# A change to a kernel

A Trainium2 kernel in raw Bass. Each change is traced through the code before it is run; then its result is given, and at the end why.

## The inputs

From the reference program:

~~~python
kernel_name = 'mk_prb_d1_jaxref_r8_417d11'
~~~

The reference program's inputs, by name, type and shape:

~~~text
L0_attn_x: float32 [32, 256, 128]
L0_attn_Wq: float32 [1024, 128]
L0_attn_Wk: float32 [1024, 128]
L0_attn_Wv: float32 [1024, 128]
L0_attn_Wg: float32 [8, 128]
L0_attn_bg: float32 [8]
L0_attn_Wdl: float32 [96, 128]
L0_attn_Lparam: float32 [8, 12]
L0_attn_Wo: float32 [128, 1024]
L0_attn_ln_g: float32 [128]
L0_attn_ln_b: float32 [128]
L0_ffn_rms_w: float32 [128]
L0_ffn_gate_w: float32 [8, 128]
L0_ffn_W1: float32 [8, 128, 512]
L0_ffn_b1: float32 [8, 512]
L0_ffn_W2: float32 [8, 512, 128]
L0_ffn_b2: float32 [8, 128]
~~~

## The kernel

This version passes the check below. Parts that the changes do not touch are left out, as marked.

~~~python
from contextlib import ExitStack
import concourse.bass as bass
import numpy as np
from concourse import mybir
ALU = mybir.AluOpType
ACT = mybir.ActivationFunctionType
F32 = mybir.dt.float32
F32R = mybir.dt.float32r
I32 = mybir.dt.int32
U32 = mybir.dt.uint32
BF16 = mybir.dt.bfloat16
AX_X = mybir.AxisListType.X
P = 128
NB, T, D = 32, 256, 128
H = 8
LV = 9
TW = 4
NP3 = 3
HG = 4
VR = NP3 * TW * LV
CR = NP3 * HG * LV
KR = VR + TW
LW = T - TW + P
NT = NB * T // P
E, F = 8, 512
FT = F // P
# ... lines 27 to 29 left out
VC = H * LV
# ... lines 31 to 36 left out
ST = NT + E
GRP = 4
NG = NT // GRP
CONSTS = 8
NS = 4
def bf16_bits(a):
    return (np.ascontiguousarray(a, np.float32).view(np.uint32) >> 16).astype(np.uint16)
def level_constants():
    d = np.arange(TW)[:, None] - (np.arange(LW)[None, :] - (T - TW))
    lvl = np.where(d <= 0, 0, np.floor(np.log2(np.maximum(d, 1))).astype(int) + 1)
    m = np.zeros((KR, LW), np.float32)
    for p in range(NP3):
# ... lines 49 to 52 left out
    own = np.zeros((VR, T), np.float32)
    for r in range(VR):
        own[r] = np.arange(T) % TW == (r // LV) % TW
    causal = np.zeros((TW, H, T), np.float32)
    for q in range(TW):
        causal[q, :, q::TW] = BIG
    rep = np.zeros((CR, HG, VR), np.float32)
    for p in range(NP3):
        for h in range(HG):
            for q in range(TW):
                for l in range(LV):
                    rep[(p * HG + h) * LV + l, h, (p * TW + q) * LV + l] = 1
    return {
        "c_level": bf16_bits(m), "c_own": own, "c_causal": bf16_bits(causal.reshape(TW, H * T)),
# ... lines 67 to 73 stand in the diff
    ctx = ExitStack()
    with ctx:
        def sb(name, shape, dt=F32):
            return ctx.enter_context(nc.sbuf_tensor(name, shape, dt))
        def psum(name, shape):
            return ctx.enter_context(nc.psum_tensor(name, shape, F32))
        def sem(name):
            return ctx.enter_context(nc.semaphore(name))
        level = sb("level", [KR, LW], BF16)
        own = sb("own", [VR, T])
        rep = sb("rep", [CR, HG, VR], BF16)
        ident = sb("ident", [P, P])
        before = sb("before", [P, P], BF16)
        allones = sb("allones", [P, P], BF16)
# ... lines 88 to 94 stand in the diff
        idle0 = sb("idle0", [1, 1])
        idle = sb("idle", [1, 1])
        wlog = sb("wlog", [P, 2 * VC])
        wlog_p = sb("wlog_p", [P, 2, 2 * VC], F32R)
        zbias = sb("zbias", [VC, 2])
        lng = sb("lng", [P, D])
        lnb = sb("lnb", [P, D])
        wstage = sb("wstage", [P, 4, H * D])
        w1 = wstage[:].rearrange("p a b -> p (a b)").rearrange("p (e f) -> p e f", e=E)
        w2 = sb("w2", [P, E, FT, D])
        m_p = sb("m_p", [P, 2, H, D], F32R)
# ... lines 106 to 112 stand in the diff
        dev = sb("dev", [P, NT])
        lnv = sb("lnv", [P, NT])
        rstd = sb("rstd", [P, NT])
        msq = sb("msq", [P, NT])
# ... lines 117 to 123 stand in the diff
        slotst = sb("slotst", [P, 4], U32)
        got = sb("got", [P, 4, D])
        base = sb("base", [P, 2, 4, D])
        xnb = sb("xnb", [P, 2, D])
        xT_p = sb("xT_p", [P, 2, 2, T], F32R)
# ... lines 129 to 137 left out
        p3 = sb("p3", [VC, NP3, T], BF16)
# ... lines 139 to 148 left out
        y = sb("y", [P, 2, D])
        eflat = expo[:].rearrange("p k h t -> p (k h t)")
        aflat = att[:].rearrange("p k h t -> p (k h t)")
        squares = eflat
        stageT = [aflat[:, 512 * k:512 * k + 512] for k in range(2)]
# ... lines 154 to 167 stand in the diff
        sc = psum("sc", [P, 2, 4, P])
        acc = psum("acc", [P, 4, D])
        arg_bank = [arg[:, k].rearrange("p h t -> p (h t)") for k in range(2)]
        ybank = [acc[:, 2, :], misc[:, 2, 0:D]]
        def staggered(stages, eng):
            low, high = -3, ST + 1
            start, end = NS, (ST - NS) // NS * NS
            def step(k, q, static):
                for off, stage_ in stages:
                    if not static or 0 <= k + off < ST:
                        stage_(k + off, (q + off) % NS)
            for k in range(low, start):
                step(k, k % NS, True)
            with eng.Fori(start // NS, end // NS) as i:
                for q in range(NS):
                    step(NS * i + q, q, False)
            for k in range(end, high):
                step(k, k % NS, True)
        def rounds_of(b):
            if b is None:
                return PREPARE
            if isinstance(b, int) and b == NB - 1:
                return [r for r in BESIDE if r[0] == "U"]
            if isinstance(b, int) and b == NB - 2:
# ... lines 192 to 195 left out
        def count_before(b, full, prepare, short):
            if b is None:
                return 0
            return full * b + (prepare - (short if isinstance(b, int) and b == NB - 1 else 0))
# ... lines 200 to 203 left out
        def bank(b, r):
            shift = 2 if isinstance(b, int) and b == NB - 1 else 0
            return rounds_of(b).index(r) % BANKS if b is None else (len(PREPARE) - shift + rounds_of(b).index(r)) % BANKS
        assert len(BESIDE) % BANKS == 0
        w_in = sem("w_in")
        gate_in = sem("gate_in")
        wlog_in = sem("wlog_in")
        w2_in = sem("w2_in")
        wstage_in = sem("wstage_in")
        base_in0 = sem("base_in0")
        base_in1 = sem("base_in1")
# ... lines 215 to 221 stand in the diff
        ssq_done = sem("ssq_done")
        rstd_step = sem("rstd_step")
        rstd_done = sem("rstd_done")
        xn_done = sem("xn_done")
        rr_step = sem("rr_step")
# ... lines 227 to 243 left out
        w1_ready = sem("w1_ready")
# ... lines 245 to 265 left out
        orstd_done = sem("orstd_done")
        y_done = sem("y_done")
        y_step = sem("y_step")
        scored = sem("scored")
        res_done = sem("res_done")
# ... lines 271 to 283 stand in the diff
        row_out = [sem(f"row_out{q}") for q in range(4)]
        xs_in = [sem(f"xs_in{q}") for q in range(NS)]
        y_out = [sem(f"y_out{q}") for q in range(NS)]
        got_in = [sem(f"got_in{q}") for q in range(4)]
        base_in, base_out = [base_in0, base_in1], [base_out0, base_out1]
        x_dram = a["x"].rearrange("(n p) d -> p n d", p=P)
        out_dram = out.rearrange("(n p) d -> p n d", p=P)
        rows_dram = nc.dram_tensor("rows_by_slot", (ST * P, XW), F32, kind="Internal").ap()
        y_dram = nc.dram_tensor("y_by_slot", (ST * P, D), F32, kind="Internal").ap()
# ... lines 293 to 298 left out
        def _(sp):
            def chunk(c):
                sp.dma_start(xn_all[:, c * XC:(c + 1) * XC, 0:D], x_dram[:, c * XC:(c + 1) * XC, :]).then_inc(x_in[c], 16)
            def flat(t):
                names = " ".join("abcd"[:len(t.shape) - 1])
                return t[:] if len(t.shape) == 2 else t[:].rearrange(f"p {names} -> p ({names})")
            chunk(0)
            chunk(1)
            for dst, name in ((ident, "c_ident"), (gate, "gate"), (rmsw, "rmsw")):
                sp.dma_start(dst[:], a[name]).then_inc(gate_in, 16)
            sp.dma_start(wstage[:], a["w4"].rearrange("k p d -> p k d")).then_inc(wstage_in, 16)
            for dst, name in ((wlog, "wlog"), (zbias, "zbias")):
# ... lines 311 to 319 stand in the diff
            sp.dma_start(flat(w2), a["w2"]).then_inc(w2_in, 16)
            def load_base(b, k, half):
                for n in range(2):
                    if half and n == 1:
                        sp.dma_start(base[:, k, 2:4, :], out_dram[:, bass.ds(2 * b - NB, 2), :]).then_inc(base_in[k], 16)
                    elif half:
                        sp.dma_start(base[:, k, 0:2, :], x_dram[:, bass.ds(2 * b, 2), :]).then_inc(base_in[k], 16)
                    else:
                        sp.dma_start(base[:, k, n:n + 1, :], x_dram[:, bass.ds(2 * b + n, 1), :]).then_inc(base_in[k], 16)
            def store(b, i, k, half):
                if half:
                    sp.wait_ge(res_done, 2 * b - (NB - 2))
                    sp.dma_start(out_dram[:, bass.ds(2 * b, 2), :], base[:, k, 0:2, :]).then_inc(base_out[k], 16)
                    sp.dma_start(out_dram[:, bass.ds(2 * b - NB, 2), :], base[:, k, 2:4, :]).then_inc(base_out[k], 16)
                else:
                    sp.wait_ge(y_step, 3 * b + 3)
                    for n in range(2):
                        sp.dma_start(out_dram[:, bass.ds(2 * b + n, 1), :], base[:, k, n:n + 1, :]).then_inc(base_out[k], 16)
                sp.wait_ge(base_out[k], 32 * i + 32)
            def value_rows(c):
                for p in range(NP3):
                    sp.wait_ge(part_step, 5 * c + (2, 4, 5)[p])
                    for g in range(2):
                        n = HG * LV
                        sp.dma_start(vparts[p * n:(p + 1) * n, g, :], p3[g * n:(g + 1) * n, p, :]).then_inc(vrows, 16)
            load_base(0, 0, False)
            load_base(1, 1, False)
            sp.wait_ge(mn_full, 4)
            sp.dma_start(flat(wstage), a["w1"]).then_inc(w1_in, 16)
            sp.wait_ge(zero_set, 1)
            sp.dma_start(rows_tiles, rowst[:, 0:1, :].broadcast_to([P, ST, XW])).then_inc(zeroed, 16)
# ... lines 351 to 357 left out
            with sp.Fori(1, HALF // 2 - 1) as i:
# ... lines 359 to 362 left out
            for q in range(4):
                sp.wait_ge(row_out[q], 16 * HALF)
            sp.wait_ge(av_done, 3 * HALF)
            for q in range(NS):
                sp.dma_start(xs[:, q, :], rows_tiles[:, q, :]).then_inc(xs_in[q], 16)
            for q in range(NS):
                sp.wait_ge(xf_done, q + 1)
                sp.dma_start(xs[:, q, :], rows_tiles[:, NS + q, :]).then_inc(xs_in[q], 16)
            def exchange(k, q, last):
                sp.wait_ge(yx_done, k + 1)
                sp.dma_start(y_tiles[:, bass.ds(k, 1), :], yb[:, q:q + 1, :]).then_inc(y_out[q], 16)
                if not last:
                    sp.wait_ge(xf_done, k + (NS + 1))
                    sp.dma_start(xs[:, q:q + 1, :], rows_tiles[:, bass.ds(k + 2 * NS, 1), :]).then_inc(xs_in[q], 16)
            with sp.Fori(0, ST // NS - 2) as i:
                for q in range(NS):
                    exchange(NS * i + q, q, False)
            for k in range(ST - 2 * NS, ST):
                exchange(k, k % NS, True)
            body(HALF, HALF // 2, 0, False, True)
            body(HALF + 1, HALF // 2, 1, True, True)
            with sp.Fori(HALF // 2 + 1, NB // 2 - 1) as i:
# ... lines 385 to 390 left out
        def _(pe):
            def three_passes(dst, lhs, rhs):
                nc.tensor.matmul(dst, lhs(0), rhs(0), start=True, stop=False)
                nc.tensor.matmul(dst, lhs(0), rhs(1), start=False, stop=False)
                return nc.tensor.matmul(dst, lhs(1), rhs(0), start=False, stop=True)
            def mn_products():
                pe.wait_ge(wstage_in, 16)
                for k in range(4):
                    src = 2 * (k // 2)
                    for q in range(4):
                        h = 4 * (k % 2) + q
                        dst = (sc[:, k % 2] if k < 2 else misc[:, k - 1, :].rearrange("p (h d) -> p h d", d=D))[:, q]
                        mm = nc.tensor.matmul(dst, wstage[:, src, h * D:(h + 1) * D], wstage[:, src + 1, h * D:(h + 1) * D],
                                              start=True, stop=True)
                    mm.then_inc(mn_full, 1)
            def router(c):
                groups = range(c * NG // 4, (c + 1) * NG // 4)
                pe.wait_ge(xn_done, c + 1)
                for j in groups:
                    for n in range(GRP):
                        mm = nc.tensor.transpose(arg_bank[j % 2][:, n * P:(n + 1) * P], xn_all[:, j * GRP + n, 0:D], ident[:])
                    mm.then_inc(turned, 1)
# ... lines 413 to 415 left out
            def logit_group(j):
                pe.wait_ge(unturned, j + 1)
                for n in range(GRP):
                    at = (j * GRP + n) * E
                    mm = nc.tensor.matmul(acc[:].rearrange("p a d -> p (a d)")[:, at:at + E], stageT[j % 2][:, n * P:(n + 1) * P], gate[:],
                                          start=True, stop=True, skip_group_check=True)
                mm.then_inc(logit_full, 1)
            def ranks():
                pe.wait_ge(onehot_done, 1)
                nc.tensor.matmul(arg_bank[0], before[:], onehot, start=True, stop=True)
                nc.tensor.matmul(arg_bank[1], allones[:], onehot, start=True, stop=True).then_inc(rank_full, 1)
# ... lines 427 to 429 left out
            def r_turn(b, r, c):
                pe.wait_ge(xnb_done, c + 1)
                free_bank(b, r)
                for n in range(2):
                    mm = nc.tensor.transpose(misc[:, bank(b, r), n * P:(n + 1) * P], xnb[:, n], ident[:])
                mm.then_inc(misc_full, 1)
            def r_logits(b, r, k, turn):
                pe.wait_ge(misc_used, nth(b, turn) + 1)
                free_bank(b, r)
                for g in range(2):
                    mm = three_passes(misc[0:VC, bank(b, r), g * T:(g + 1) * T], lambda p: wlog_p[:, p, g * VC:(g + 1) * VC],
                                      lambda p: xT_p[:, k, p, :])
                mm.then_inc(misc_full, 1)
            def r_z(b, k, part):
                for n in part:
                    r = f"Z{n}"
                    free_bank(b, r)
                    for q in range(2):
                        mm = three_passes(misc[:, bank(b, r), q * T:(q + 1) * T], lambda p: m_p[:, p, 2 * n + q, :],
                                          lambda p: xT_p[:, k, p, :])
                    mm.then_inc(misc_full, 1)
            def r_u(b, k, part):
                for n in part:
# ... lines 453 to 455 left out
                    three_passes(misc[:, bank(b, r), :], lambda p: xT_p[:, k, p, ks * P:(ks + 1) * P],
                                 lambda p: n_p[:, p, half * 512:(half + 1) * 512]).then_inc(misc_full, 1)
            def r_gt(b, c):
                pe.wait_ge(scan_done, c + 1)
                free_bank(b, "GT")
                for n in range(2):
                    mm = nc.tensor.transpose(misc[:, bank(b, "GT"), n * VC:(n + 1) * VC], gsum[:, n * P:(n + 1) * P], ident[0:VC, 0:VC])
                mm.then_inc(misc_full, 1)
            def r_v(b, c, n):
                r = f"V{n}"
                pe.wait_ge(vrows, NP3 * 2 * 16 * c + NP3 * 2 * 16)
                free_bank(b, r)
                for q in range(2):
                    h = 2 * n + q
                    mm = nc.tensor.matmul(misc[0:VR, bank(b, r), q * T:(q + 1) * T], rep[:, h % HG, :], vparts[:, h // HG, :],
                                          start=True, stop=True)
                mm.then_inc(misc_full, 1)
            def arguments(b, k, n, first):
# ... lines 474 to 478 left out
                for j in range(P // TW):
                    t = qt * P + j * TW
                    w = T - TW - (t - ks * P)
                    mm = nc.tensor.matmul(arg[:, j // 16, :, (j % 16) * TW:(j % 16 + 1) * TW], level[:, w:w + P],
                                          val[:, :, t:t + TW], start=(j % 16 == 0), stop=True, skip_group_check=True)
                mm.then_inc(arg_full, 1)
            def scores(b, k, n, first, halves=(0, 1)):
                ks, qt = UNITS[n]
                for half in halves:
# ... lines 488 to 491 left out
                    three_passes(sc[:, half], lambda p: xT_p[:, k, p, ks * P:(ks + 1) * P],
                                 lambda p: z_p[:, p, 4 * half:4 * half + 4, qt * P:(qt + 1) * P]).then_inc(s_full, 1)
            def weigh(b, n, first, heads=range(H)):
# ... lines 495 to 500 left out
                for h in heads:
                    mm = nc.tensor.matmul(acc[:, qt, :], att[:, n, h, :], u[:, ks, h * D:(h + 1) * D],
                                          start=(h == 0 and n < 2), stop=(h == H - 1 and n != 1))
                if H - 1 in heads:
                    mm.then_inc(av_done, 1)
            def body(b, k, first=False, left=NB, seam=False):
# ... lines 507 to 535 left out
                weigh(b, 1, first, first_heads)
                if one:
                    for n in range(3):
                        r_v(b, c, n)
                weigh(b, 1, first, last_heads)
# ... lines 541 to 579 stand in the diff
            pe.wait_ge(gate_ready, 1)
            router(0)
            router(1)
            pe.wait_ge(mn_used, 4)
            r_turn(None, "T0", 0)
# ... lines 585 to 590 left out
            pe.wait_ge(w_in, W_IN)
# ... lines 592 to 612 left out
        def _(act):
            nc.scalar.preload_act_table_set("natural_log_exp_and_others")
            act.wait_ge(const_set, CONSTS)
            def high(b, r, dst, src):
                act.wait_ge(misc_full, nth(b, r) + 1)
                nc.scalar.copy(dst, src).then_inc(high_done, 1)
# ... lines 619 to 623 left out
            def spread(c):
                act.wait_ge(ssq_done, c + 1)
                t = slice(c * XC, (c + 1) * XC)
                nc.scalar.activation(lnv[:, t], dev[:, t], ACT.Ln, bias=consts[:, 0:1], scale=1.0 / D).then_inc(rstd_step, 1)
                act.wait_ge(rstd_step, c + 1)
                nc.scalar.activation(rstd[:, t], lnv[:, t], ACT.Exp, scale=-0.5).then_inc(rstd_done, 1)
            def turned_out(c, part=range(NG // 4)):
                for j in (c * NG // 4 + n for n in part):
# ... lines 632 to 634 left out
                    nc.scalar.copy(stageT[j % 2], arg_bank[j % 2]).then_inc(unturned, 1)
            def turn(b, r, k):
                high(b, r, xT_p[:, k, 0, :], misc[:, bank(b, r), 0:T])
            def logits(b, r):
                act.wait_ge(misc_full, nth(b, r) + 1)
                for g in range(2):
                    nc.scalar.activation(zz[:, g, :], misc[0:VC, bank(b, r), g * T:(g + 1) * T], ACT.Identity,
                                         bias=zbias[:, g:g + 1]).then_inc(zz_done, 1)
            def softlog(b, r, c):
# ... lines 644 to 646 left out
                nc.scalar.activation(na[:], na[:], ACT.Ln, bias=consts[0:VC, 1:2]).then_inc(l1_done, 1)
            def loglam(c):
                act.wait_ge(sp_done, c + 1)
                nc.scalar.activation(lnlam[:], zz[:, 0, :], ACT.Ln, bias=consts[0:VC, 2:3]).then_inc(lnlam_done, 1)
            def z_out(b, part):
                for n in part:
                    high(b, f"Z{n}", z_p[:, 0, 2 * n:2 * n + 2, :], misc[:, bank(b, f"Z{n}"), :].rearrange("p (h t) -> p h t", h=2))
            def exps(b, k, n, first):
# ... lines 655 to 659 left out
                for h in range(H):
                    ins = nc.scalar.activation(expo[:, m, h, :].rearrange("p (a c) -> p a c", a=2), arg[:, :, h, :], ACT.Exp,
                                               bias=negG[:, k, ks, h:h + 1])
                ins.then_inc(exp_done, 1)
            def out_rstd(b):
                act.wait_ge(ostat_done, b + 1)
                nc.scalar.activation(orstd[:], odev[:], ACT.Ln, bias=consts[:, 0:1], scale=1.0 / D).then_inc(olog_done, 1)
                act.wait_ge(olog_done, b + 1)
                nc.scalar.activation(orstd[:], orstd[:], ACT.Exp, scale=-0.5).then_inc(orstd_done, 1)
            def body(b, k, first=False, left=NB):
# ... lines 670 to 681 left out
                    turn(b, "T", k)
                if one:
                    z_out(b, (0, 1))
                if two:
                    logits(b, "DL")
# ... lines 687 to 704 stand in the diff
            square(1)
            spread(1)
            for k in range(2):
                act.wait_ge(mn_full, 3 + k)
                nc.scalar.copy(n_p[:, 0, 512 * k:512 * k + 512], misc[:, 1 + k, :]).then_inc(n_high, 1)
# ... lines 710 to 726 left out
            nc.scalar.activation(lnv[:], msq[:], ACT.Ln, bias=consts[:, 3:4], scale=1.0 / D).then_inc(rr_step, 1)
# ... lines 728 to 748 left out
        def _(dve):
            nc.vector.memset(rowst[:, 0, :], 0.0).then_inc(zero_set, 1)
            fills = [(consts[:, 0:1], 1e-5), (consts[:, 1:2], 1.0), (consts[:, 2:3], LAM_MIN), (consts[:, 3:4], 1e-6), (ones[:], 1.0),
                     (ones128[:], 1.0), (idle0[:], 0.0), (xn_all[:, :, D:XW], 0.0)]
            assert len(fills) == CONSTS
            for dst, v in fills:
                nc.vector.memset(dst, v).then_inc(const_set, 1)
            def col(t, c):
                return t[:, c * XC:(c + 1) * XC].rearrange("p (t a) -> p t a", a=1).broadcast_to([P, XC, D])
            def centre(c):
# ... lines 759 to 761 left out
                nc.vector.tensor_reduce(ssum[:, t], xc, AX_X, ALU.add).then_inc(chunk_step, 1)
                dve.wait_ge(chunk_step, 3 * c + 1)
                nc.vector.tensor_scalar(mean[:, t], ssum[:, t], 1.0 / D, None, ALU.mult).then_inc(chunk_step, 1)
                dve.wait_ge(chunk_step, 3 * c + 2)
                nc.vector.tensor_tensor(xc, xc, col(mean, c), ALU.subtract).then_inc(chunk_step, 1)
            def deviation(c):
                dve.wait_ge(sq_done, c + 1)
                nc.vector.tensor_reduce(dev[:, c * XC:(c + 1) * XC], squares.rearrange("p (t d) -> p t d", d=D), AX_X,
                                        ALU.add).then_inc(ssq_done, 1)
            def scale(c):
                xc = xn_all[:, c * XC:(c + 1) * XC, 0:D]
                dve.wait_ge(rstd_done, c + 1)
                nc.vector.tensor_tensor(xc, xc, col(rstd, c), ALU.mult).then_inc(xn_done, 1)
            def split_weights():
# ... lines 776 to 779 left out
                for k in range(2):
                    dve.wait_ge(mn_full, 1 + k)
                    hi, lo = m_p[:, 0, 4 * k:4 * k + 4, :], m_p[:, 1, 4 * k:4 * k + 4, :]
                    nc.vector.tensor_scalar(hi, sc[:, k], float(D) ** -0.5, None, ALU.mult).then_inc(mn_step, 1)
                    dve.wait_ge(mn_step, k + 1)
                    nc.vector.scalar_tensor_tensor(out=lo, in0=sc[:, k], scalar=float(D) ** -0.5, in1=as_f32(hi), op0=ALU.mult,
                                                   op1=ALU.subtract).then_inc(mn_used, 1)
                for k in range(2):
                    dve.wait_ge(n_high, k + 1)
                    at = slice(512 * k, 512 * k + 512)
                    nc.vector.tensor_tensor(n_p[:, 1, at], misc[:, 1 + k, :], as_f32(n_p[:, 0, at]), ALU.subtract).then_inc(mn_used, 1)
            def low(b, r, dst, src, hi):
                dve.wait_ge(high_done, nth_cut(b, r) + 1)
                nc.vector.tensor_tensor(dst, src, as_f32(hi), ALU.subtract).then_inc(misc_used, 1)
            def turn(b, r, k):
                low(b, r, xT_p[:, k, 1, :], misc[:, bank(b, r), 0:T], xT_p[:, k, 0, :])
            def z_out(b, part):
                for n in part:
                    low(b, f"Z{n}", z_p[:, 1, 2 * n:2 * n + 2, :], misc[:, bank(b, f"Z{n}"), :].rearrange("p (h t) -> p h t", h=2),
                        z_p[:, 0, 2 * n:2 * n + 2, :])
            def u_out(b, part):
                for n in part:
                    dve.wait_ge(misc_full, nth(b, f"U{n}") + 1)
                    nc.vector.tensor_copy(u[:, n // 2, (n % 2) * 512:(n % 2 + 1) * 512], misc[:, bank(b, f"U{n}"), :]).then_inc(misc_used, 1)
            def minus_abs(c):
                dve.wait_ge(zz_done, 2 * c + 2)
                nc.vector.scalar_tensor_tensor(out=na[:], in0=zz[:], scalar=-1.0, in1=zz[:], op0=ALU.mult, op1=ALU.min).then_inc(misc_used, 1)
            def softplus_scan(c):
                dve.wait_ge(l1_done, c + 1)
                nc.vector.scalar_tensor_tensor(out=zz[:], in0=zz[:], scalar=0.0, in1=na[:], op0=ALU.max, op1=ALU.add).then_inc(sp_done, 1)
                dve.wait_ge(sp_done, c + 1)
                nc.vector.tensor_tensor_scan(gsum[:], ones[:], zz[:, 1, :], 0.0, ALU.mult, ALU.subtract).then_inc(scan_done, 1)
            def parts(c, first=False):
                dve.wait_ge(lnlam_done, c + 1)
                dve.wait_ge(scan_done, c + 1)
                nc.vector.tensor_tensor(v32[:], lnlam[:], gsum[:], ALU.add).then_inc(part_step, 1)
                if not first:
                    dve.wait_ge(vrows, NP3 * 2 * 16 * c)
# ... lines 818 to 825 left out
            def gates_out(b, k):
                dve.wait_ge(misc_full, nth(b, "GT") + 1)
                src = misc[:, bank(b, "GT"), 0:2 * VC].rearrange("p (a h l) -> p a h l", a=2, l=LV)[:, :, :, 0]
                nc.vector.tensor_scalar(negG[:, k], src, -1.0, None, ALU.mult).then_inc(misc_used, 1)
            def values_out(b, part=range(4)):
                for n in part:
                    r = f"V{n}"
                    dve.wait_ge(misc_full, nth(b, r) + 1)
                    nc.vector.tensor_tensor(val[0:VR, 2 * n:2 * n + 2, :], misc[0:VR, bank(b, r), :].rearrange("p (h t) -> p h t", h=2),
                                            own[:].rearrange("p (a t) -> p a t", a=1).broadcast_to([VR, 2, T]), ALU.mult).then_inc(misc_used, 1)
            def products(b, k, n, first, halves=(0, 1)):
# ... lines 837 to 841 left out
                for half in halves:
                    dve.wait_ge(s_full, 6 * b + (2 * n + half + 1))
                    nc.vector.tensor_tensor(att[:, n, 4 * half:4 * half + 4, :], sc[:, half], expo[:, m, 4 * half:4 * half + 4, :],
                                            ALU.mult).then_inc(mult_done, 1)
            def moments(st, total, diff, mu, dv, done, c):
                nc.vector.tensor_tensor(diff[:], st[:, :, 1], st[:, :, 4], ALU.subtract).then_inc(done, 1)
                nc.vector.tensor_tensor(total[:], st[:, :, 1:3], st[:, :, 4:6], ALU.add).then_inc(done, 1)
                dve.wait_ge(done, c + 2)
                nc.vector.tensor_tensor(diff[:], diff[:], diff[:], ALU.mult).then_inc(done, 1)
                nc.vector.tensor_scalar(mu[:], total[:, :, 0], 0.5, None, ALU.mult).then_inc(done, 1)
                dve.wait_ge(done, c + 4)
                return nc.vector.scalar_tensor_tensor(out=dv[:], in0=diff[:], scalar=D / 4.0, in1=total[:, :, 1], op0=ALU.mult, op1=ALU.add)
            def statistics(b):
                dve.wait_ge(av_done, 3 * b + 3)
                nc.vector.tensor_tensor(o[:], acc[:, 0:2, :], xn_all[:, bass.ds(2 * b, 2), 0:D], ALU.add).then_inc(ln_step, 1)
# ... lines 857 to 861 left out
            def normalise(b):
                if not (isinstance(b, int) and b == 0):
                    dve.wait_ge(y_step, 3 * b)
                dve.wait_ge(orstd_done, b + 1)
                nc.vector.tensor_scalar(y[:, 0, :], o[:, 0, :], omean[:, 0:1], orstd[:, 0:1], ALU.subtract, ALU.mult).then_inc(ln_step, 1)
                nc.vector.tensor_scalar(y[:, 1, :], o[:, 1, :], omean[:, 1:2], orstd[:, 1:2], ALU.subtract, ALU.mult).then_inc(y_done, 1)
# ... lines 868 to 897 left out
            def sort():
                count = [0]
                def then(ins):
                    count[0] += 1
                    ins.then_inc(sort_step, 1)
                    dve.wait_ge(sort_step, count[0])
                def te(x):
                    return x.rearrange("p (t e) -> p t e", e=E)
                def over_e(col):
                    return col.rearrange("p (t a) -> p t a", a=1).broadcast_to([P, NT, E])
                def over_t(row, n=NT):
                    return row.rearrange("p (a e) -> p a e", a=1).broadcast_to([P, n, E])
# ... lines 910 to 914 left out
                rms = xn_all[:, :, C_RMS:C_RMS + 1].broadcast_to([P, NT, E])
                then(nc.vector.tensor_tensor(te(logit), te(acc[:].rearrange("p a d -> p (a d)")), rms, ALU.mult))
                then(nc.vector.tensor_reduce(top, te(logit), AX_X, ALU.max))
                then(nc.vector.tensor_tensor(te(gap), te(logit), over_e(top), ALU.subtract))
                then(nc.vector.tensor_scalar(low, gap, 0.0, float(E), ALU.is_lt, ALU.mult))
                then(nc.vector.tensor_tensor(te(low), te(low), over_t(eid[:]), ALU.add))
                then(nc.vector.tensor_reduce(expert, te(low), AX_X, ALU.min))
                then(nc.vector.tensor_tensor(te(oh), over_t(eid[:]), over_e(expert), ALU.is_equal))
                nc.vector.tensor_copy(onehot, oh).then_inc(onehot_done, 1)
                dve.wait_ge(score_exp, 1)
                then(nc.vector.tensor_reduce(top, te(gap), AX_X, ALU.add))
                then(nc.vector.reciprocal(xn_all[:, :, C_SCORE], top))
                yield
                dve.wait_ge(rank_full, 1)
                then(nc.vector.tensor_copy(pos, arg_bank[1]))
                for e in range(E):
                    ins = nc.vector.tensor_tensor_scan(te(carry)[:, :, e], ones128[:, 0:NT], te(pos)[:, :, e], 0.0, ALU.mult, ALU.add)
                    if e < E - 1:
                        ins.then_inc(sort_step, 1)
                        count[0] += 1
                then(ins)
                nc.vector.tensor_copy(total, te(carry)[:, NT - 1, :]).then_inc(sort_step, 1)
                count[0] += 1
                then(nc.vector.tensor_tensor(pos, carry, pos, ALU.subtract))
                kp = kP[:].rearrange("p (a t) -> p a t", a=1).broadcast_to([P, E, NT])
                many = total.rearrange("p (e a) -> p e a", a=1).broadcast_to([P, E, NT])
                g7 = grid[7].rearrange("p (e t) -> p e t", e=E)
                then(nc.vector.tensor_tensor(g7, many, kp, ALU.is_gt))
                then(nc.vector.tensor_reduce(tiles, g7, AX_X, ALU.add))
                then(nc.vector.tensor_tensor_scan(ends, ones128[:, 0:E], tiles, 0.0, ALU.mult, ALU.add))
                then(nc.vector.tensor_tensor(starts, ends, tiles, ALU.subtract))
                then(nc.vector.tensor_scalar(starts, starts, float(P), None, ALU.mult))
                then(nc.vector.tensor_tensor(te(pos), te(pos), over_t(starts), ALU.add))
                then(nc.vector.tensor_tensor(pos, pos, arg_bank[0], ALU.add))
                then(nc.vector.tensor_tensor(pos, pos, oh, ALU.mult))
                then(nc.vector.tensor_reduce(expert, te(pos), AX_X, ALU.add))
                then(nc.vector.tensor_copy(slot[:], expert))
                tg = tgrid.rearrange("p (t e) -> p t e", e=E)
                tid = tileid[:].rearrange("p (t a) -> p t a", a=1).broadcast_to([P, ST, E])
# ... lines 954 to 960 stand in the diff
                    dve.wait_ge(xs_in[q], 16 * ((k - q) // NS) + 16 if isinstance(k, int) else 4 * (k - q) + 16)
# ... lines 962 to 982 stand in the diff
            scale(0)
            deviation(1)
            scale(1)
            centre(2)
# ... lines 987 to 999 left out
            nc.vector.tensor_tensor(msq[:], dev[:], rstd[:], ALU.mult).then_inc(rr_step, 1)
            dve.wait_ge(rr_step, 1)
            nc.vector.tensor_tensor(msq[:], msq[:], rstd[:], ALU.mult).then_inc(rr_step, 1)
            dve.wait_ge(w_in, W_IN)
# ... lines 1004 to 1023 left out
        def _(pool):
            def pair(t):
                return t[:].rearrange("p (a d) -> p a d", a=1).broadcast_to([P, 2, D])
            def stage_x(b):
                nc.gpsimd.tensor_copy(xnb[:], xn_all[:, bass.ds(2 * b, 2), 0:D]).then_inc(xnb_done, 1)
            def carry_wait():
                nc.gpsimd.tensor_tensor(idle[:], idle0[:], idle0[:], ALU.add)
            def send_rows(b, first):
# ... lines 1032 to 1034 left out
                nc.gpsimd.tensor_copy(slotst[:], slot[:, bass.ds(4 * b, 4)]).then_inc(row_copy, 1)
                nc.gpsimd.tensor_copy(rowst[:], xn_all[:, bass.ds(4 * b, 4), :]).then_inc(row_copy, 1)
                pool.wait_ge(row_copy, 2 * b + 2)
                carry_wait()
                for q in range(4):
                    nc.gpsimd.indirect_dma_start(out=rows_dram, out_offset=bass.IndirectOffsetOnAxis(ap=slotst[:, q:q + 1], axis=0),
                                                 in_=rowst[:, q, :], in_offset=None).then_inc(row_out[q], 16)
            def fetch_rows(b):
                if not (isinstance(b, int) and b == HALF):
                    pool.wait_ge(res_done, 2 * b - NB)
                nc.gpsimd.tensor_copy(slotst[:, 0:2], slot[:, bass.ds(2 * b, 2)]).then_inc(slot_copy, 1)
                nc.gpsimd.tensor_copy(slotst[:, 2:4], slot[:, bass.ds(2 * b - NB, 2)]).then_inc(slot_copy, 1)
                pool.wait_ge(slot_copy, 2 * b - (NB - 2))
                carry_wait()
                for q in range(4):
                    nc.gpsimd.indirect_dma_start(out=got[:, q, :], out_offset=None, in_=y_dram,
                                                 in_offset=bass.IndirectOffsetOnAxis(ap=slotst[:, q:q + 1], axis=0)).then_inc(got_in[q], 16)
            def finish(b, i, k, half):
                pool.wait_ge(y_done, b + 1)
                pool.wait_ge(ln_step, 4 * b + 4)
                nc.gpsimd.tensor_tensor(y[:], y[:], pair(lng), ALU.mult).then_inc(y_step, 1)
                pool.wait_ge(y_step, 3 * b + 1)
                nc.gpsimd.tensor_tensor(y[:], y[:], pair(lnb), ALU.add).then_inc(y_step, 1)
                pool.wait_ge(base_in[k], 32 * i + 32)
                pool.wait_ge(y_step, 3 * b + 2)
                nc.gpsimd.tensor_tensor(base[:, k, 0:2, :], base[:, k, 0:2, :], y[:], ALU.add).then_inc(y_step, 1)
                if half:
                    for q in range(4):
                        pool.wait_ge(got_in[q], 16 * b - 16 * (HALF - 1))
                    for n, t in ((0, 2 * b), (1, 2 * b - NB)):
                        score = xn_all[:, bass.ds(t, 2), C_SCORE:C_SCORE + 1].broadcast_to([P, 2, D])
                        nc.gpsimd.tensor_tensor(got[:, 2 * n:2 * n + 2, :], got[:, 2 * n:2 * n + 2, :], score, ALU.mult).then_inc(scored, 1)
                    pool.wait_ge(y_step, 3 * b + 3)
                    for n in range(2):
                        pool.wait_ge(scored, 2 * b - (NB - n - 1))
                        part = base[:, k, 2 * n:2 * n + 2, :]
                        nc.gpsimd.tensor_tensor(part, part, got[:, 2 * n:2 * n + 2, :], ALU.add).then_inc(res_done, 1)
            def body(b, i, k, half, first=False, more=True):
                if more:
                    pool.wait_ge(misc_full, nth(None if first else b - 1, "T1" if first else "T") + 1)
                    stage_x(b + 2)
                if half:
                    fetch_rows(b - 1)
                elif not (isinstance(b, int) and b == HALF):
# ... lines 1079 to 1102 stand in the diff
            nc.gpsimd.tensor_scalar(wstage[:].rearrange("p a b -> p (a b)"), wstage[:].rearrange("p a b -> p (a b)"), rmsw[:, 0:1], None,
                                    ALU.mult).then_inc(w1_ready, 1)
            pool.wait_ge(sorted_, 1)
            pool.wait_ge(zeroed, 16)
            body(0, 0, 0, False, first=True)
# ... lines 1108 to 1111 left out
            for q in range(NS):
                pool.wait_ge(y_out[q], 16 * (ST // NS))
            body(HALF, HALF // 2, 0, False)
            body(HALF + 1, HALF // 2, 1, True)
            with pool.Fori(HALF // 2 + 1, NB // 2 - 1) as i:
                body(2 * i, i, 0, True)
                body(2 * i + 1, i, 1, True)
            body(NB - 2, NB // 2 - 1, 0, True, more=False)
            body(NB - 1, NB // 2 - 1, 1, True, more=False)
# ... lines 1121 to 1127 stand in the diff
    from concourse import mybir as _mybir
    from concourse.bass_utils import run_bass_kernel_spmd as _run
    g = {n: _np.asarray(v) for n, v in inputs.items()}
    wdl = g["L0_attn_Wdl"].reshape(H, 12, D)[:, :LV].reshape(VC, D)
    wgr = _np.repeat(g["L0_attn_Wg"], LV, axis=0)
    lp = g["L0_attn_Lparam"][:, :LV].reshape(VC)
    bg = _np.repeat(g["L0_attn_bg"], LV)
    by_head = lambda w: w.reshape(H, D, D).transpose(1, 0, 2).reshape(D, H * D)
    data = {
        "x": g["L0_attn_x"].reshape(NB * T, D),
        "wlog": _np.concatenate([wdl, wgr]).T, "zbias": _np.stack([lp, bg], 1),
        "lng": _np.tile(g["L0_attn_ln_g"][None], (P, 1)), "lnb": _np.tile(g["L0_attn_ln_b"][None], (P, 1)),
# ... lines 1140 to 1146 stand in the diff
    }
    nc = _bacc.Bacc("TRN2", target_bir_lowering=False, num_devices=1)
    arrays, args = {}, {}
    for name in NAMES:
        v = _np.ascontiguousarray(data[name])
        arrays[f"in_{name}"] = v
        args[name] = nc.dram_tensor(f"in_{name}", v.shape, _mybir.dt.from_np(v.dtype), kind="ExternalInput").ap()
    out = nc.dram_tensor("out_0", (NB * T, D), _mybir.dt.from_np(_np.dtype("float32")), kind="ExternalOutput").ap()
    build(nc, args, out)
    r = _run(nc, [arrays], core_ids=[0])
    return r.results[0]["out_0"].reshape(NB, T, D)
~~~

## The check

Each version is built for the chip and then run in the instruction-level simulator with its race detector on. The run must end, and the outputs must be finite and agree with the reference within bounds. A version can fail by a data race, a semaphore race, a deadlock, NaN or inf, wrong values, a read of memory that it has not written, or a refusal by the build. The simulator fills memory that was never written with NaN and refuses most reads of bytes that still belong to an earlier tile. The race detector takes semaphore waits and drains, with what follows from them, as order. Queue order serves between TensorE's matmuls and transposes, except in the row-tile case below; on another engine it does not order a compute instruction's write after an earlier compute instruction's read, whatever the distance. It also counts as data races, when nothing orders them, two engines on one PSUM bank and 32-partition quadrant, reads included; two matmuls from different row tiles of one tiling mode into one bank and quadrant; and two Pool instructions in which different Q7 cores both read or both write the same 16 partitions, the cores being counted from each operand's start partition. A wait on an engine's compute instruction covers its earlier compute instructions. Most reads of SBUF or PSUM bytes last written under another tensor's name are refused, padding included.

## Change 1, to the kernel above

~~~diff
--- before.py
+++ after.py
@@ -67,7 +67,6 @@
         "c_before": bf16_bits(np.triu(np.ones((P, P), np.float32), 1)), "c_all": bf16_bits(np.ones((P, P), np.float32)),
         "c_eid": np.tile(np.arange(E, dtype=np.float32), (P, 1)), "c_kP": np.tile(P * np.arange(NT, dtype=np.float32), (P, 1)),
         "c_tile": np.tile(np.arange(ST, dtype=np.float32), (P, 1)),
-        "c_prow": np.stack([np.arange(NP3 * E) % E, -1.0 * (np.arange(NP3 * E) >= E), -1.0 * (np.arange(NP3 * E) >= 2 * E)], 1).astype(np.float32),
         "c_rep": bf16_bits(rep.reshape(CR, HG * VR)), "c_ident": np.eye(P, dtype=np.float32),
     }
 def build(nc, a, out):
@@ -88,7 +87,6 @@
         eid = sb("eid", [P, E])
         kP = sb("kP", [P, NT])
         tileid = sb("tileid", [P, ST])
-        prow = sb("prow", [NP3 * E, 3])
         ones128 = sb("ones128", [P, P])
         ones = sb("ones", [VC, T])
         consts = sb("consts", [P, 4])
@@ -106,7 +104,8 @@
         n_p = sb("n_p", [P, 2, H * D], F32R)
         gate = sb("gate", [P, E])
         rmsw = sb("rmsw", [P, 1])
-        bparts = sb("bparts", [NP3 * E, F + D], BF16)
+        b1t = sb("b1t", [P, E, FT])
+        b2row = sb("b2row", [P, E, D])
         xn_all = sb("xn_all", [P, NT, XW])
         ssum = sb("ssum", [P, NT])
         mean = sb("mean", [P, NT])
@@ -117,7 +116,6 @@
         slot = sb("slot", [P, NT], U32)
         texp = sb("texp", [P, ST])
         texpi = sb("texpi", [1, ST], I32)
-        tsel = sb("tsel", [NP3 * E, ST])
         small = sb("small", [P, 8, E])
         small64 = sb("small64", [P, 2, NT])
         rowst = sb("rowst", [P, 4, XW])
@@ -154,14 +152,11 @@
         grid = [(eflat, aflat)[k // 4][:, 512 * (k % 4):512 * (k % 4) + 512] for k in range(8)]
         onehot = grid[6][:, 0:NT * E // 2].bitcast(BF16)
         tgrid = eflat[:, 0:ST * E]
-        bias32 = sb("bias32", [NP3 * E, F + D])
-        biasr = sb("biasr", [NP3 * E, F + D])[:]
         xs = eflat[:, 0:NS * XW].rearrange("p (k d) -> p k d", k=NS)
         xf = eflat[:, 528:528 + 2 * D].rearrange("p (k d) -> p k d", k=2)
-        hb = eflat[:, 1024:1024 + 2 * F].rearrange("p (k f) -> p k f", k=2)
+        w1cur = eflat[:, 1024:1024 + 2 * F].rearrange("p (k f) -> p k f", k=2)
         hT = aflat[:, 0:2 * F].rearrange("p (k f) -> p k f", k=2)
         xfT = aflat[:, 1024:1024 + 2 * D].rearrange("p (k d) -> p k d", k=2)
-        sel = aflat[0:NP3 * E, 1280:1280 + NS * D // 2].bitcast(BF16).rearrange("p (k d) -> p k d", k=NS)
         yb = got
         misc = psum("misc", [P, BANKS, 512])
         arg = psum("arg", [P, 2, H, 64])
@@ -215,7 +210,6 @@
         base_out0 = sem("base_out0")
         base_out1 = sem("base_out1")
         const_set = sem("const_set")
-        bias_step = sem("bias_step")
         gate_ready = sem("gate_ready")
         chunk_step = sem("chunk_step")
         sq_done = sem("sq_done")
@@ -271,13 +265,11 @@
         row_copy = sem("row_copy")
         slot_copy = sem("slot_copy")
         xf_done = sem("xf_done")
-        sel_done = sem("sel_done")
+        w1_done = sem("w1_done")
         xT_full = sem("xT_full")
         xT_done = sem("xT_done")
         h_full = sem("h_full")
         h_done = sem("h_done")
-        hT_full = sem("hT_full")
-        hT_done = sem("hT_done")
         yx_full = sem("yx_full")
         yx_done = sem("yx_done")
         x_in = [sem(f"x_in{c}") for c in range(4)]
@@ -311,9 +303,9 @@
                 sp.dma_start(dst[:], a[name]).then_inc(wlog_in, 16)
             chunk(2)
             chunk(3)
-            for dst, name in ((prow, "c_prow"), (bias32, "bias"), (eid, "c_eid"), (kP, "c_kP"), (tileid, "c_tile"), (own, "c_own"),
+            for dst, name in ((b1t, "b1t"), (b2row, "b2row"), (eid, "c_eid"), (kP, "c_kP"), (tileid, "c_tile"), (own, "c_own"),
                               (lng, "lng"), (lnb, "lnb")):
-                sp.dma_start(dst[:], a[name]).then_inc(w_in, 16)
+                sp.dma_start(flat(dst), a[name]).then_inc(w_in, 16)
             for dst, name in ((before, "c_before"), (allones, "c_all"), (level, "c_level"), (rep, "c_rep")):
                 sp.dma_start(flat(dst), a[name].bitcast(BF16)).then_inc(w_in, 16)
             sp.dma_start(val[VR:KR].rearrange("p h t -> p (h t)"), a["c_causal"].bitcast(BF16)).then_inc(w_in, 16)
@@ -541,39 +533,35 @@
                 if one:
                     r_v(b, c, 3)
             def experts():
-                def expert_of(n, k):
+                def expert_of(k):
                     return nc.tensor.value_load(texpi[0:1, bass.ds(k, 1)], min_val=0, max_val=E - 1)
                 def turn_rows(k, q):
                     pe.wait_ge(xf_done, k + 1)
                     nc.tensor.transpose(sc[:, q % 2, 0, :], xf[:, q % 2, :], ident[:]).then_inc(xT_full, 1)
                 def hidden(k, q):
-                    e = expert_of(0, k)
                     pe.wait_ge(xT_done, k + 1)
-                    pe.wait_ge(sel_done, k + 1)
-                    nc.tensor.matmul(arg_bank[q % 2], sel[:, q, :], bparts[:, 0:F], start=True, stop=False)
-                    nc.tensor.matmul(arg_bank[q % 2], xfT[:, q % 2, :], w1[:, bass.ds(e, 1), :].rearrange("p a f -> p (a f)"),
-                                     start=False, stop=True).then_inc(h_full, 1)
-                def turn_hidden(k, q):
-                    pe.wait_ge(h_done, k + 1)
+                    pe.wait_ge(w1_done, k + 1)
+                    if not (isinstance(k, int) and k < 2):
+                        pe.wait_ge(h_done, FT * k - FT)
                     for t in range(FT):
-                        mm = nc.tensor.transpose(misc[:, q % 2, t * P:(t + 1) * P], hb[:, q % 2, t * P:(t + 1) * P], ident[:])
-                    mm.then_inc(hT_full, 1)
+                        mm = nc.tensor.matmul(arg_bank[q % 2][:, t * P:(t + 1) * P], w1cur[:, q % 2, t * P:(t + 1) * P], xfT[:, q % 2, :],
+                                              start=True, stop=True)
+                    mm.then_inc(h_full, 1)
                 def project(k, q):
-                    e = expert_of(1, k)
-                    pe.wait_ge(hT_done, k + 1)
+                    e = expert_of(k)
                     if not (isinstance(k, int) and k < 2):
                         pe.wait_ge(yx_done, k - 1)
-                    nc.tensor.matmul(ybank[q % 2], sel[:, q, :], bparts[:, F:F + D], start=True, stop=False)
                     for t in range(FT):
+                        pe.wait_ge(h_done, FT * k + (t + 1))
                         mm = nc.tensor.matmul(ybank[q % 2], hT[:, q % 2, t * P:(t + 1) * P],
-                                              w2[:, bass.ds(e, 1), t, :].rearrange("p a d -> p (a d)"), start=False, stop=(t == FT - 1))
+                                              w2[:, bass.ds(e, 1), t, :].rearrange("p a d -> p (a d)"), start=(t == 0), stop=(t == FT - 1))
                     mm.then_inc(yx_full, 1)
                 weigh(HALF - 1, 2, False)
                 pe.wait_ge(w2_in, 16)
                 pe.wait_ge(w1_ready, 1)
                 pe.wait_ge(misc_used, nth(HALF - 1, "V3") + 1)
                 pe.wait_ge(mult_done, 6 * HALF)
-                staggered(((2, turn_rows), (1, hidden), (0, turn_hidden), (-1, project)), pe)
+                staggered(((2, turn_rows), (1, hidden), (0, project)), pe)
                 pe.wait_ge(yx_done, ST)
             mn_products()
             pe.wait_ge(gate_in, 48)
@@ -687,18 +675,16 @@
                 if one:
                     z_out(b, (2, 3))
             def experts():
-                def rows_turned(k, q):
-                    act.wait_ge(xT_full, k + 1)
+                def silu(k, q):
+                    e = nc.scalar.value_load(texpi[0:1, bass.ds(k, 1)], min_val=0, max_val=E - 1)
                     if not (isinstance(k, int) and k < 2):
-                        act.wait_ge(h_full, k - 1)
-                    nc.scalar.copy(xfT[:, q % 2, :], sc[:, q % 2, 0, :]).then_inc(xT_done, 1)
-                def silu(k, q):
+                        act.wait_ge(yx_full, k - 1)
                     act.wait_ge(h_full, k + 1)
-                    if not (isinstance(k, int) and k < 2):
-                        act.wait_ge(hT_full, k - 1)
-                    nc.scalar.activation(hb[:, q % 2, :], arg_bank[q % 2], ACT.Silu).then_inc(h_done, 1)
+                    for t in range(FT):
+                        nc.scalar.activation(hT[:, q % 2, t * P:(t + 1) * P], arg_bank[q % 2][:, t * P:(t + 1) * P], ACT.Silu,
+                                             bias=b1t[:, bass.ds(e, 1), t]).then_inc(h_done, 1)
                 nc.scalar.preload_act_table_set("silu_and_others")
-                staggered(((2, rows_turned), (1, silu)), act)
+                staggered(((1, silu),), act)
                 nc.scalar.preload_act_table_set("natural_log_exp_and_others")
             square(0)
             spread(0)
@@ -954,7 +940,6 @@
                 then(nc.vector.tensor_tensor(tg, over_t(ends, ST), tid, ALU.is_le))
                 then(nc.vector.tensor_reduce(texp[:], tg, AX_X, ALU.add))
                 then(nc.vector.tensor_scalar(texp[:], texp[:], float(E - 1), None, ALU.min))
-                then(nc.vector.tensor_scalar(tsel[:], texp[0:NP3 * E, :], prow[:, 0:1], None, ALU.is_equal))
                 nc.vector.tensor_copy(texpi[:], texp[0:1, :]).then_inc(sorted_, 1)
             def experts():
                 def scale_rows(k, q):
@@ -962,21 +947,23 @@
                     if not (isinstance(k, int) and k < 2):
                         dve.wait_ge(xT_full, k - 1)
                     nc.vector.tensor_scalar(xf[:, q % 2, :], xs[:, q, 0:D], xs[:, q, C_RMS:C_RMS + 1], None, ALU.mult).then_inc(xf_done, 1)
-                def select(k, q):
-                    if not (isinstance(k, int) and k < NS):
-                        dve.wait_ge(yx_full, k - 3)
-                    nc.vector.tensor_scalar(sel[:, q, :], ones128[0:NP3 * E, :], tsel[:, bass.ds(k, 1)], None, ALU.mult).then_inc(sel_done, 1)
-                def hidden_turned(k, q):
-                    dve.wait_ge(hT_full, k + 1)
+                def fetch_w1(k, q):
+                    e = nc.vector.value_load(texpi[0:1, bass.ds(k, 1)], min_val=0, max_val=E - 1)
                     if not (isinstance(k, int) and k < 2):
-                        dve.wait_ge(yx_full, k - 1)
-                    nc.vector.tensor_copy(hT[:, q % 2, :], misc[:, q % 2, :]).then_inc(hT_done, 1)
+                        dve.wait_ge(h_full, k - 1)
+                    nc.vector.tensor_copy(w1cur[:, q % 2, :], w1[:, bass.ds(e, 1), :].rearrange("p a f -> p (a f)")).then_inc(w1_done, 1)
+                def rows_turned(k, q):
+                    dve.wait_ge(xT_full, k + 1)
+                    nc.vector.tensor_copy(xfT[:, q % 2, :], sc[:, q % 2, 0, :]).then_inc(xT_done, 1)
                 def output(k, q):
+                    e = nc.vector.value_load(texpi[0:1, bass.ds(k, 1)], min_val=0, max_val=E - 1)
                     dve.wait_ge(yx_full, k + 1)
                     if not (isinstance(k, int) and k < NS):
                         dve.wait_ge(y_out[q], 16 * ((k - q) // NS) if isinstance(k, int) else 4 * (k - q))
-                    nc.vector.tensor_copy(yb[:, q, :], ybank[q % 2]).then_inc(yx_done, 1)
-                staggered(((3, scale_rows), (2, select), (0, hidden_turned), (-1, output)), dve)
+                    nc.vector.tensor_tensor(yb[:, q, :], ybank[q % 2], b2row[:, bass.ds(e, 1), :].rearrange("p a d -> p (a d)"),
+                                            ALU.add).then_inc(yx_done, 1)
+                dve.wait_ge(w1_ready, 1)
+                staggered(((-1, output), (3, scale_rows), (2, fetch_w1), (2, rows_turned)), dve)
             centre(0)
             centre(1)
             deviation(0)
@@ -1079,24 +1066,12 @@
                     send_rows(b, first)
                 if not first:
                     finish(b - 1, i - (1 - k), 1 - k, half)
-            bw = lambda c: prow[:, c:c + 1].broadcast_to([NP3 * E, F + D])
             pool.wait_ge(const_set, CONSTS)
             pool.wait_ge(gate_in, 48)
             nc.gpsimd.tensor_scalar(gate[:], gate[:], rmsw[:, 0:1], None, ALU.mult).then_inc(gate_ready, 1)
             pool.wait_ge(xn_done, 1)
             stage_x(0)
             pool.wait_ge(w_in, W_IN)
-            steps = [(bparts[:], bias32[:], None), (biasr, bparts[:], 1), (bias32[:], bias32[:], biasr), (bparts[:], bias32[:], None),
-                     (biasr, bparts[:], 2), (bparts[:], bias32[:], biasr)]
-            for n, (dst, src, by) in enumerate(steps):
-                if by is None:
-                    ins = nc.gpsimd.tensor_copy(dst, src)
-                elif isinstance(by, int):
-                    ins = nc.gpsimd.tensor_tensor(dst, src, bw(by), ALU.mult)
-                else:
-                    ins = nc.gpsimd.tensor_tensor(dst, src, by, ALU.add)
-                ins.then_inc(bias_step, 1)
-                pool.wait_ge(bias_step, n + 1)
             pool.wait_ge(misc_full, nth(None, "T0") + 1)
             stage_x(1)
             pool.wait_ge(w1_in, 16)
@@ -1121,7 +1096,7 @@
             fetch_rows(NB - 1)
             finish(NB - 1, NB // 2 - 1, 1, True)
 NAMES = ["x", "wlog", "zbias", "lng", "lnb", "w4", "c_level", "c_own", "c_causal", "c_rep", "c_ident",
-         "gate", "rmsw", "bias", "w1", "w2", "c_before", "c_all", "c_eid", "c_kP", "c_tile", "c_prow"]
+         "gate", "rmsw", "b1t", "b2row", "w1", "w2", "c_before", "c_all", "c_eid", "c_kP", "c_tile"]
 def kernel(**inputs):
     import numpy as _np
     import concourse.bacc as _bacc
@@ -1140,7 +1115,8 @@
         "w4": _np.stack([by_head(g["L0_attn_Wq"]), by_head(g["L0_attn_Wk"]), by_head(g["L0_attn_Wv"]),
                          by_head(g["L0_attn_Wo"].T)]),
         "gate": g["L0_ffn_gate_w"].T, "rmsw": g["L0_ffn_rms_w"][:, None],
-        "bias": _np.tile(_np.concatenate([g["L0_ffn_b1"], g["L0_ffn_b2"]], 1), (NP3, 1)),
+        "b1t": g["L0_ffn_b1"].reshape(E, FT, P).transpose(2, 0, 1).reshape(P, E * FT),
+        "b2row": _np.tile(g["L0_ffn_b2"].reshape(1, E * D), (P, 1)),
         "w1": g["L0_ffn_W1"].transpose(1, 0, 2).reshape(D, E * F),
         "w2": g["L0_ffn_W2"].reshape(E, FT, P, D).transpose(2, 0, 1, 3).reshape(P, E * FT * D),
         **level_constants(),
~~~

### Trace

1. The diff, in order.
   - Constants: `c_prow` goes.
   - SBUF: `prow`, `bparts`, `tsel`, `bias32`, `biasr` go; `b1t` [P,8,4] and `b2row` [P,8,128] come.
   - Views: `hb` (eflat 1024:2048) becomes `w1cur`; `sel` goes.
   - Semaphores: `bias_step`, `sel_done`, `hT_full`, `hT_done` go; `w1_done` comes.
   - SP: two of the eight `w_in` loads change, through `flat`.
   - PE: `hidden` writes four transposed blocks to `arg_bank`; `turn_hidden` goes; `project` has offset 0.
   - ACT: only `silu`, in four pieces with a bias, into `hT`.
   - DVE: `fetch_w1`, `rows_turned`, and an `output` that adds `b2row`. `select`, `hidden_turned` and the `tsel` step go.
   - Pool: the six bias steps go. Host: new arrays.

2. Space and load counts. Removed per partition: 12 + 1280 + 288 + 2560 + 2560 = 6700 bytes. Added: 128 + 4096 = 4224. Usage falls. `w_in` had 8 + 4 + 1 = 13 loads and still has 13, so the total of 208 that `W_IN` must match is unchanged. `flat(b1t)` yields [P,32] and `flat(b2row)` [P,1024], matching the host arrays.

3. Arithmetic. `w1cur` block t is [D, 128 hidden] as stationary operand and `xfT` is [D, 128 rows], so the product is [hidden, rows], the layout `project` needs in `hT`. Hidden index is t*128+p; `b1.reshape(E, FT, P).transpose(2, 0, 1)` puts b1[e, t*128+p] at [p, e, t]. `w2` uses the same split. `b2row` repeats b2[e] on each partition. The RMS weight is already in `w1` through `w1_ready`. Values agree.

4. Does `start=True` four times in one `arg_bank` damage earlier blocks? The Trainium skill's PSUM page says that flag clears written bits, not data, over the bank and quadrants. Each block is one complete matmul and nothing accumulates, so the data stays. `project` begins with `start=(t == 0)` and adds t=1..3 in the same bank, with no other start there in between: `hidden(k+1)` is issued before `project(k)`, in another bank.

5. Index trips. ST = 64+8 = 72; static steps are -3..3, loop steps 4..67, static 68..72. DVE at step s runs `output(s-1)`, `scale_rows(s+3)`, `fetch_w1(s+2)`, `rows_turned(s+2)`. PE runs `turn_rows(s+2)`, `hidden(s+1)`, `project(s)`. ACT runs `silu(s+1)`. At step 4, `output(3)` sits in the loop: its `y_out` wait is 4*(3-3)=0, harmless; for k=7 it is 16. The last step gives `output(71)`.

6. Is there a cycle of waits? First trips: DVE -3 does `scale_rows(0)`. At -2 it does `scale_rows(1)`, `fetch_w1(0)`, then waits `xT_full` 1, which PE gives at -2 after `xf_done` 1. PE -1 runs `turn_rows(1)`, `hidden(0)` (needs `xT_done` 1, `w1_done` 1). Middle, s=10: DVE `output(9)` needs `project(9)` at PE step 9. Before it PE needs `xf_done` 12 (DVE step 8), `xT_done` 11 (DVE step 8), `h_done` 36 (`silu(8)`), then `h_done` 40 from `silu(9)`, which needs `yx_full` 8 and `h_full` 10. All are earlier. `scale_rows(13)` needs `exchange(5)`, hence `yx_done` 6 and `xf_done` 10, both earlier. Last, `output(71)` needs `project(71)`, with `h_done` 288 = 4*72. Every edge points backwards.

7. Buffer reuse.
   - `w1cur[q%2]`: `fetch_w1(k)` waits `h_full` k-1, so `hidden(k-2)` has read it.
   - `xfT[q%2]`: `rows_turned(k)` has no `h_full` wait of its own. `fetch_w1(k)` just before it in the same DVE step makes it, which closes the question.
   - `hT[q%2]`: `silu(k)` waits `yx_full` k-1, so `project(k-2)` is done.
   - `xf`: `scale_rows(k)` still waits `xT_full` k-1.
   - `sc[:, q%2]`: `turn_rows(k)` follows `hidden(k-2)`, which waited `xT_done` k-1, so the copy out is over.
   - `arg_bank[q%2]`: `hidden(k)` waits `h_done` 4k-4, the end of `silu(k-2)`; ACT may then read only the other bank.
   - `ybank`: `yx_done` k-1 is kept. `output(k)` reads acc while `project(k+1)` writes misc bank 2, or the reverse.

8. First writes over attention data. Does the first `fetch_w1` overwrite `expo` while DVE products still read it? Queue order does not settle that on DVE. `scale_rows(0)` waits `xs_in`; SP issued that load after `av_done` 3*HALF, whose PE matmuls follow `mult_done` 6*HALF, so the products are finished. The same chain frees `att` for `xfT`. `silu(0)` overwrites `att` after `h_full` 1, behind the last `weigh` on PE. `hidden(0)` no longer hears from an ACT copy, but PE's `mult_done` 6*HALF covers products that consume the exponentials, so ACT has left the arg banks. The exact `exp_done` lines are left out; the multiply must read them.
   `project(0)` writes the acc bank that `statistics` reads. It used to be ordered by DVE's `hT_done`; now `hidden(0)` waits DVE's `w1_done`, also an instruction of `experts`, so it covers the same DVE predecessors.

9. Register loads. ACT and DVE now read `texpi`. ACT's load comes before its own waits; in the bodies ACT waits `misc_full` of matmuls that reuse banks freed by DVE after the sort. The `free_bank` body is left out, but `r_turn` and the rest call it, and `r_logits` prints a `misc_used` wait. DVE's load of its own write is covered through Pool: Pool waits `sorted_` before body 0, and DVE's `normalise` waits on Pool's `y_step`. DVE waits `w1_ready` itself. `b1t` on ACT arrives through PE's `w_in` wait and `h_full`; `b2row` through DVE's.

10. Legality. `output` reads one PSUM and one SBUF tensor. The bias is a [P,1] pointer at a register-held offset; per the Trainium skill's ScalarE page, bias may be a per-partition pointer, and the old DVE `select` already used a register-offset scalar. PSUM is not touched by Pool. No half-precision operand meets an fp32 one in the new matmuls.

11. Removed Pool block. Its waits were on `bias_step` only. `stage_x(1)` still waits for `T0`, so `xnb` is free, and `w1_in` still guards the weight scaling. The fall-through to the later bodies: ACT exps and DVE products overwrite these areas after PE's `arg_full` and `s_full`, and PE has consumed `w1_done`, `xT_done` and all `h_done`, plus `yx_done` 72.

12. Weighing. No fault was met. The riskiest access is `rows_turned` writing `xfT` without its own `h_full` wait, closed by `dve.wait_ge(h_full, k - 1)` in the preceding `fetch_w1`. What remains open is unprinted lines and the builder's handling of a dynamic ACT bias. The forecast is a pass.

Verdict before the run: it passes the check (chance of passing: 83 in 100).

### Result

The version passed the check. It also gave the right result on a Trainium2 chip.

## Why change 1 passed

A near version failed with a data race:

~~~text
PsumBankConflict: PSUM bank conflict (core 0): Activation READ(arg) and the earlier PE WRITE(arg) both use PSUM bank 3, partitions 0-31, and nothing orders them: the earlier instruction is PE instruction #3274 and engine Activation is only synchronized with PE instructions through #3271.
Prior Instruction I-1894 :  PE Matmult out=[dt.float32@arg_set+384:[[1024, 128], [1, 128]]] in=[dt.float32@att_set+1024:[[3072, 128], [1, 128]], dt.float32@expo_set+1408:[[2048, 128], [1, 128]]] start_tensor_calc=True stop_tensor_calc=True tile_size=(128, 128) tile_position=(0, 0)  update:S[h_full]++1
[cut]
~~~

From that version to this one:

~~~diff
--- before.py
+++ after.py
@@ -545,6 +545,7 @@
                         pe.wait_ge(h_done, FT * k - FT)
                     for t in range(FT):
-                        nc.tensor.matmul(arg_bank[q % 2][:, t * P:(t + 1) * P], w1cur[:, q % 2, t * P:(t + 1) * P], xfT[:, q % 2, :],
-                                         start=True, stop=True, skip_group_check=True).then_inc(h_full, 1)
+                        mm = nc.tensor.matmul(arg_bank[q % 2][:, t * P:(t + 1) * P], w1cur[:, q % 2, t * P:(t + 1) * P], xfT[:, q % 2, :],
+                                              start=True, stop=True)
+                    mm.then_inc(h_full, 1)
                 def project(k, q):
                     e = expert_of(k)
@@ -679,6 +680,6 @@
                     if not (isinstance(k, int) and k < 2):
                         act.wait_ge(yx_full, k - 1)
+                    act.wait_ge(h_full, k + 1)
                     for t in range(FT):
-                        act.wait_ge(h_full, FT * k + (t + 1))
                         nc.scalar.activation(hT[:, q % 2, t * P:(t + 1) * P], arg_bank[q % 2][:, t * P:(t + 1) * P], ACT.Silu,
                                              bias=b1t[:, bass.ds(e, 1), t]).then_inc(h_done, 1)
@@ -950,5 +951,5 @@
                     e = nc.vector.value_load(texpi[0:1, bass.ds(k, 1)], min_val=0, max_val=E - 1)
                     if not (isinstance(k, int) and k < 2):
-                        dve.wait_ge(h_full, FT * k - FT)
+                        dve.wait_ge(h_full, k - 1)
                     nc.vector.tensor_copy(w1cur[:, q % 2, :], w1[:, bass.ds(e, 1), :].rearrange("p a f -> p (a f)")).then_inc(w1_done, 1)
                 def rows_turned(k, q):
~~~

The place most easily broken is `arg_bank[q % 2]`. PE fills it with four matmuls in `hidden`, and ACT reads it in four pieces in `silu`. The pieces use disjoint columns but lie in one bank.

The deciding rule is in the stated check and on the Trainium skill's PSUM page: two engines on one bank and quadrant need an order, whichever columns they touch.

Here `mm.then_inc(h_full, 1)` fires once, on the fourth matmul, and ACT waits `act.wait_ge(h_full, k + 1)` before its first piece. In the other direction, PE waits `h_done` 4k-4, the end of `silu(k-2)`, so ACT can then be reading only the other bank.

The near version incremented `h_full` on every matmul and waited `FT * k + (t + 1)` before each piece. Its first piece was therefore released by block 0's matmul while blocks 1 to 3 were still due. The message fits: the write at `arg_set+384` starts at column 384, which is t=3 of the even bank. ACT was ordered only through #3271, three instructions before #3274, so the reader is likely the t=0 piece. The element counts were right and each block was finished before it was read; only the bank was shared.

The skill page measures a TensorE write against a ScalarE read on one bank and quadrant as `PSUM_COLLISION`. The near version on a chip: not run.

The trace in hindsight. The forecast was right. Step 7 carried most of it: `hidden(k)` waits `h_done` 4k-4, the end of `silu(k-2)`. The opposite direction, ACT starting only after all four matmuls, appears only as counts, `h_full` 10 in step 6 and `h_full` 1 in step 8. It was never tested as a bank conflict, and step 12 ranked `xfT` as riskier. Recounted: 6700 and 4224 bytes, 13 loads, 72 tiles, `h_done` 36, 40 and 288. Step 8 leaned on the unprinted `exp_done` lines, and step 9 on `free_bank`, whose body is left out. The passing run settles for the simulator the doubt about a register-offset ACT bias, and the chip run gave the right result with it.

To carry over. When one PSUM bank and quadrant is filled by several matmuls with no wait for a drain between them, and drained in pieces by another engine, check that the drain's first wait covers the last matmul into that bank and quadrant, and that the next fill waits for the last drain. Order per column block is not enough.
